# A change to a kernel

A Trainium2 kernel in raw Bass. Each change is traced through the code before it is run; then its result is given, and at the end why.

## The inputs

From the reference program:

~~~python
kernel_name = 'mk_adj_preln_d1_adj_r2_d87f23'
_drawn_inputs = setup_inputs
def setup_inputs(seed: int=0):
    np.random.seed(seed)
    _w = jnp.asarray
    def _rec_inputs():
        import jax
        import jax.numpy as jnp
        _gk = jax.random.key(seed)
        x = -0.0002928 + 1 * jax.random.normal(jax.random.fold_in(_gk, 1), (4096, 512), jnp.float32)
        _a = jax.random.bernoulli(jax.random.fold_in(_gk, 2), 0.000976562, (4096, 4096))
        _a = jnp.logical_or(_a, jnp.swapaxes(_a, -1, -2))
        _a = jnp.logical_or(_a, jnp.eye(4096, dtype=bool))
        _af = _a.astype(jnp.float32)
        adj = _af
        return (x, adj)
    x, adj = _rec_inputs()
    def _L0_gnn_setup():
        import jax, jax.numpy as jnp
        import numpy as np
        import math
        SENT_DIM = 512
        N_SENT = 2048
        key = jax.random.key(seed)
        ks = jax.random.split(key, 8)
        D = SENT_DIM
        s = 1.0 / math.sqrt(D)
        return {'sent_embed': jax.random.normal(ks[0], (N_SENT, D), dtype=jnp.float32), 'adj_tensor': jax.random.randint(ks[1], (N_SENT, N_SENT), 0, 2).astype(jnp.float32), 'W_q': jax.random.uniform(ks[2], (D, D), jnp.float32, -s, s), 'b_q': jax.random.uniform(ks[3], (D,), jnp.float32, -s, s), 'W_k': jax.random.uniform(ks[4], (D, D), jnp.float32, -s, s), 'b_k': jax.random.uniform(ks[5], (D,), jnp.float32, -s, s), 'W_v': jax.random.uniform(ks[6], (D, D), jnp.float32, -s, s), 'b_v': jax.random.uniform(ks[7], (D,), jnp.float32, -s, s)}
    _L0_gnn_all = _L0_gnn_setup()
    _L0_gnn_in = {k: v for k, v in _L0_gnn_all.items() if k in ('W_q', 'b_q', 'W_k', 'b_k', 'W_v', 'b_v')}
    del _L0_gnn_all
    return {'x': x, 'adj': adj, 'L0_gnn_W_q': _L0_gnn_in['W_q'], 'L0_gnn_b_q': _L0_gnn_in['b_q'], 'L0_gnn_W_k': _L0_gnn_in['W_k'], 'L0_gnn_b_k': _L0_gnn_in['b_k'], 'L0_gnn_W_v': _L0_gnn_in['W_v'], 'L0_gnn_b_v': _L0_gnn_in['b_v']}
def setup_inputs(seed=0):
    import zlib
    import numpy as np
    out = dict(_drawn_inputs(seed))
    spreads = {}
    factors = {'L0_gnn_W_q': 5.579,
     'L0_gnn_b_q': 8.0,
     'L0_gnn_W_k': 5.623,
     'L0_gnn_b_k': 8.0,
     'L0_gnn_b_v': 3.31}
    for name, (base, spread) in spreads.items():
        noise = np.random.default_rng([zlib.crc32(name.encode()), seed]).standard_normal(out[name].shape)
        drawn = base * np.exp(spread * noise) if base else spread * noise
        out[name] = jnp.asarray(drawn.astype(out[name].dtype))
    for name, factor in factors.items():
        out[name] = (out[name] * factor).astype(out[name].dtype)
    return out
~~~

## The kernel

This version passes the check below. Parts that the changes do not touch are left out, as marked.

~~~python
from contextlib import ExitStack
import concourse.bass as bass
from concourse import mybir
F32 = mybir.dt.float32
F16 = mybir.dt.float16
I32 = mybir.dt.int32
ALU = mybir.AluOpType
ACT = mybir.ActivationFunctionType
AX_X = mybir.AxisListType.X
ABSMAX = bass.bass_isa.ReduceOp.absmax
LARGEST = bass.bass_isa.ReduceOp.max
TOTAL = bass.bass_isa.ReduceOp.add
P = 128
NODES = 4096
DIM = 512
KC = DIM // P
TILES = NODES // P
QW = 512
QH = QW // 2
QT = QW // P
BLOCKS = NODES // QW
PAIRS = TILES // 2
STEPS = BLOCKS * PAIRS
TURN = 12
QUAD = 4
QUADS = TILES // QUAD
LEAD = 19
# ... lines 28 to 32 left out
V_BUFS = 3
OPS = 7
A11, A12, A22, S1, S2, S3, S4, A21 = range(8)
# ... lines 36 to 47 left out
def adj_preln_attention(nc, x, adj_t, wq, bq, wk, bk, wv_t, bv, out, g_dram, v_dram, h_dram):
    ctx = ExitStack()
    with ctx:
# ... lines 51 to 54 left out
        def sem(name):
            return ctx.enter_context(nc.semaphore(name))
        slots = sb("slots", [P, SLOTS, 2, QW], F32)
        g_buf = sb("g_buf", [P, G_BUFS, 2, OPS, 2, P], F16)
        v_buf = sb("v_buf", [P, V_BUFS, 2, 2, DIM], F16)
# ... lines 60 to 62 left out
        p_buf = sb("p_buf", [P, 5, 2, QW], F16)
        o_rows = sb("o_rows", [P, QUAD, DIM], F32)
# ... lines 65 to 72 left out
        bv_all = sb("bv_all", [P, DIM], F32)
# ... lines 74 to 79 left out
        row_out = sb("row_out", [P, QT], F32)
        u_cols = sb("u_cols", [P, KC], F32)
# ... lines 82 to 98 left out
        root = sb("root", [P, TILES], F32)
        rstd = sb("rstd", [P, TILES], F32)
        shift = sb("shift", [P, TILES], F32)
        newton = sb("newton", [P, QUAD], F32)
        def in_slots(first, count):
            return slots[:, first:first + count, :, :].rearrange("p s t n -> p (s t n)")
        wv_raw = in_slots(6, 2).rearrange("p (k n) -> p k n", k=KC)
        wk_raw = in_slots(8, 2).rearrange("p (k n) -> p k n", k=KC)
        wq_raw = in_slots(10, 2).rearrange("p (k n) -> p k n", k=KC)
        wv_pair = in_slots(16, 2).bitcast(F16).rearrange("p (s k n) -> p s k n", s=2, k=KC)
# ... lines 109 to 114 stand in the diff
        adj_buf = [adj_own[0][:, :, :], adj_own[1][:, :, :],
                   spare[:, 0:2 * QW].rearrange("p (t n) -> p t n", t=2)]
        x_rows = spare[:, 2 * QW:4 * QW].rearrange("p (t n) -> p t n", t=2)
        x_tail = run_min
        p_hi = [p_buf[:, u, :, :] for u in range(3)]
        p_lo = [p_buf[:, 3 + u, :, :] for u in range(2)]
        x_quad = [o_rows[:, :, :],
                  p_buf[:, 0:4, :, :].rearrange("p a t n -> p (a t n)").bitcast(F32).rearrange("p (t n) -> p t n", t=QUAD)]
# ... lines 123 to 125 left out
        u_row = run_min[0:1, 0, :]
        bq_wide = row_acc[:, :].rearrange("p (k n) -> p k n", k=KC)
        a_bank = [pb(f"za{u}", [P, QW]) for u in range(2)]
        b_bank = pb("zb", [P, QW])
        d_bank = pb("zd", [P, QW])
# ... lines 131 to 137 stand in the diff
            return o_bank[3] if t == 1 or t == 3 else o_bank[0] if t == TILES - 1 else o_bank[2]
        wv_loaded = sem("wv_loaded")
# ... lines 140 to 143 left out
        x_first_loaded = [sem(f"x_first_loaded{t}") for t in range(QUAD)]
# ... lines 145 to 149 left out
        v_loaded = [sem(f"v_loaded{u}") for u in range(V_BUFS)]
        h_loaded = [sem(f"h_loaded{u}") for u in range(2)]
        g_stored = [sem(f"g_stored{u}") for u in range(G_OPEN)]
        v_stored = [sem(f"v_stored{u}") for u in range(V_BUFS)]
        h_stored = [sem(f"h_stored{u}") for u in range(3)]
        stored = [sem(f"stored{u}") for u in range(QUAD)]
        ident_zero = sem("ident_zero")
        ident_ready = sem("ident_ready")
# ... lines 158 to 165 left out
        u_row_ready = sem("u_row_ready")
        u_row_copied = sem("u_row_copied")
        m_ready = sem("m_ready")
        u_ready = sem("u_ready")
        u_copied = sem("u_copied")
# ... lines 171 to 189 left out
        h_lo_ready = sem("h_lo_ready")
# ... lines 191 to 196 left out
        g_copied = sem("g_copied")
        s_seq = sem("s_seq")
        g_hi_ready = sem("g_hi_ready")
        g_lo_ready = sem("g_lo_ready")
# ... lines 201 to 210 left out
        m2_copied = sem("m2_copied")
# ... lines 212 to 231 left out
        own_sums_ready = sem("own_sums_ready")
        row_sum_ready = sem("row_sum_ready")
# ... lines 234 to 239 stand in the diff
        def slot(i):
            return slots[:, i % SLOTS, :, :]
        def g_of(i):
            if i < HELD and i % G_OPEN == G_OPEN - 1:
                return g_last
            return g_buf[:, i % G_OPEN if i < HELD else (i - HELD) % G_BUFS, :, :, :, :]
# ... lines 246 to 263 left out
        def seen(i):
            return (PAIRS - 1) * (i // PAIRS) + i % PAIRS
# ... lines 266 to 277 stand in the diff
        PARTS = LATE + 2
        block = ctx.enter_context(nc.Block())
        @block.sync
        def _(sp):
            x_quads = x.rearrange("(g t p) d -> g p t d", t=QUAD, p=P)
            out_quads = out.rearrange("(g t p) d -> g p t d", t=QUAD, p=P)
            def load_x(q):
                if q >= 2:
                    sp.wait_ge(normed, QUAD * (q - 2) + QUAD)
                sp.dma_start(x_quad[q % 2], x_quads[q]).then_inc(x_loaded[q % 2], 16)
# ... lines 288 to 302 left out
            def load_v(n):
                if n < V_BUFS:
                    sp.wait_ge(v_stored[n], 16 * ((PAIRS - 1 - n) // V_BUFS + 1))
                else:
                    sp.wait_ge(o_done, QT * (n - V_BUFS) + QT)
                sp.dma_start(v_buf[:, n % V_BUFS, :, :, :], v_dram[keys_of(n)]).then_inc(v_loaded[n % V_BUFS], 16)
# ... lines 309 to 316 left out
            def load_x_rows(s, a):
                if a == 0 and s > 0:
                    sp.wait_ge(finished, QUAD * s)
                if a == 2:
                    sp.wait_ge(finished, QUAD * s + 2)
                sp.dma_start(x_rows, x_quads[s][:, a:a + 2, :]).then_inc(x_back, 16)
            def store_v(j):
                sp.wait_ge(v_lo_ready, 2 * j + 2)
                sp.dma_start(v_dram[j], v_buf[:, j % V_BUFS, :, :, :]).then_inc(v_stored[j % V_BUFS], 16)
            def store_g(p):
                sp.wait_ge(g_lo_ready, 4 * (p // 2) + 4)
                sp.dma_start(g_dram[p], g_of(p)).then_inc(g_stored[p % G_OPEN], 16)
            def store_h(q):
                sp.wait_ge(h_lo_ready, QUAD * q + QUAD)
                sp.dma_start(h_dram[q], quad_h(q)).then_inc(h_stored[(q - 1) % 3], 16)
            def store_out(s, a):
                sp.wait_ge(finished, QUAD * s + a + 2)
                sp.dma_start(out_quads[s][:, a:a + 2, :], o_rows[:, a:a + 2, :]).then_inc(stored[a // 2], 16)
            for j, b in enumerate((bq, bk)):
                sp.dma_start(b_cols[:, j, :], b.rearrange("(k p) -> p k", p=P),
# ... lines 337 to 346 stand in the diff
                         .rearrange("p o n -> p (o n)")).then_inc(bv_loaded, 16)
            load_x(2)
            load_adj(0)
            load_adj(1)
            for g in range(QUADS + 1):
                if 1 <= g < QUADS:
                    store_h(g)
                if g == QUADS - 1:
                    load_h(1)
                if 1 <= g < QUADS:
# ... lines 357 to 373 left out
            for n in range(-3, STEPS):
# ... lines 375 to 381 left out
                if j == 0 and s + 2 < BLOCKS:
# ... lines 383 to 389 left out
                    load_x_rows(s, 0)
                if s == BLOCKS - 1 and j == 9:
# ... lines 392 to 404 stand in the diff
            nc.gpsimd.memset(ident[:, :], 0.0).then_inc(ident_zero, 1)
            nc.gpsimd.memset(log_p[:, :], LOG_P_SCALE).then_inc(log_ready, 1)
            pool.wait_ge(ident_zero, 1)
            nc.gpsimd.affine_select(out=ident[:, :], in_=ident[:, :], compare_op=ALU.not_equal, fill=1.0,
                                    base=0, pattern=[[-1, P]], channel_multiplier=1
                                    ).then_inc(ident_ready, 1)
# ... lines 411 to 415 left out
            def sum_rows(s):
                pool.wait_ge(row_acc_ready, s + 1)
                pool.wait_ge(floor_ready, min(s + 2, BLOCKS))
# ... lines 419 to 430 left out
        def _(pe):
            def transpose_h(t):
                pe.wait_ge(normed, t + 1)
                if t >= 2:
                    pe.wait_ge(h_lo_ready, t - 1)
                if 2 <= t < QUAD + 2:
                    pe.wait_ge(h_kept, t - 1)
                for k in range(KC):
                    mm = pe.transpose(hT_bank[t % 2][:, k, :], normal[t % 2][:, k * P:(k + 1) * P], ident[:, :])
                mm.then_inc(hT_ready, 1)
            def project_v(t):
                pe.wait_ge(h_lo_ready, t + 1)
# ... lines 443 to 445 left out
                elif t == 0:
                    pe.wait_ge(u_copied, 1)
# ... lines 448 to 452 left out
                span = slice(t % QUAD * P, (t % QUAD + 1) * P)
                for k in range(KC):
                    for m, (a, b) in enumerate(HI_LO):
                        mm = pe.matmul(v_bank(t)[:, :], h[:, a, k, span], wv_pair[:, b, k, :],
                                       start=(k == 0 and m == 0), stop=(k == KC - 1 and m == 2))
                mm.then_inc(v_ready, 1)
            def project_g(q, i):
                pe.wait_ge(h_lo_ready, QUAD * q + QUAD)
# ... lines 461 to 472 stand in the diff
                return [[block_h(s)[:, b, 2 * half + j, cols * QH:(cols + 1) * QH] for j in range(2)] for b in range(2)]
            def of_t(s, k):
                return [[block_t(s)[:, b, k, j, :] for j in range(2)] for b in range(2)]
            def product(i, bank, op, right, fresh):
                for j in range(2):
                    for m, (a, b) in enumerate(HI_LO):
                        mm = pe.matmul(bank[:, 0:QH], g_of(i)[:, a, op, j, :], right[b][j],
                                       start=(fresh and j == 0 and m == 0), stop=(j == 1 and m == 2),
                                       skip_group_check=not fresh)
                return mm
            def scores(i, piece):
                s, j = i // PAIRS, i % PAIRS
                a = a_bank[i % 2]
                if piece == 0:
                    if s == 0:
                        pe.wait_ge(g_lo_ready, 4 * (i // 2) + 3 + i % 2)
# ... lines 489 to 496 left out
                    product(i, a, A11, of_h(s, 0, 0), True).then_inc(m1_ready, 1)
                    if i >= 1:
                        pe.wait_ge(m2_copied, i)
                    product(i, b_bank, A12, of_h(s, 1, 0), True).then_inc(zb_ready, 1)
                if piece == 1:
# ... lines 502 to 504 left out
                    product(i, a, S2, of_t(s, T2), False).then_inc(u2_ready, 1)
                    if i >= 1:
                        pe.wait_ge(d_copied, i)
                    product(i, d_bank, S3, of_t(s, T3), True).then_inc(zd_ready, 1)
                if piece == 2:
                    pe.wait_ge(u2_copied, i + 1)
                    product(i, a, S1, of_t(s, T1), False).then_inc(u4_ready, 1)
                    pe.wait_ge(m7_copied, i + 1)
                    product(i, d_bank, A22, of_t(s, T4), False).then_inc(zd_ready, 1)
                if piece == 3:
                    pe.wait_ge(u4_copied, i + 1)
                    product(i, a, S4, of_h(s, 1, 1), False).then_inc(c12_ready, 1)
            def weigh_v(n, t):
                s, j = n // PAIRS, n % PAIRS
                if t == 0:
                    pe.wait_ge(p_hi_ready, n + 1)
                    pe.wait_ge(p_lo_ready, n + 1)
                    pe.wait_ge(v_loaded[n % V_BUFS], 16 * (n // V_BUFS + 1))
# ... lines 523 to 533 stand in the diff
                    if d == 0:
                        pe.wait_ge(wq_loaded[e], 16)
                    mm = pe.matmul(m_bank[d][:, :], wk_raw[:, e, d * P:(d + 1) * P], wq_raw[:, e, :],
                                   start=(e == 0), stop=(e == KC - 1))
                mm.then_inc(m_ready, 1)
# ... lines 539 to 542 left out
            for e in range(KC):
                pe.wait_ge(wk_loaded[e], 16)
# ... lines 545 to 564 stand in the diff
                g, i = k // QUAD, k % QUAD
# ... lines 566 to 572 left out
                elif 1 <= g <= QUADS:
# ... lines 574 to 587 left out
            pe.wait_ge(v_lo_ready, TILES)
            pe.wait_ge(g_copied, KC * QUADS)
# ... lines 590 to 611 left out
        def _(act):
            def square_root(q):
                act.wait_ge(var_ready, q + 1)
                span = slice(q * QUAD, (q + 1) * QUAD)
                nc.scalar.activation(root[:, span], var_eps[:, span], ACT.Sqrt).then_inc(root_ready, 1)
# ... lines 617 to 623 left out
            def high_h(t):
# ... lines 625 to 629 left out
                nc.scalar.copy(quad_h(q)[:, 0, :, t % QUAD * P:(t % QUAD + 1) * P], hT_bank[t % 2][:, :, :]
                               ).then_inc(h_hi_ready, 1)
            def high_v(t):
                j = t // 2
                act.wait_ge(v_ready, t + 1)
                if j >= V_BUFS:
                    act.wait_ge(v_stored[j % V_BUFS], 16 * (j // V_BUFS))
                nc.scalar.copy(v_buf[:, j % V_BUFS, t % 2, 0, :], v_bank(t)[:, :]).then_inc(v_hi_ready, 1)
# ... lines 638 to 647 stand in the diff
                    pair = 2 * q + u
                    act.wait_ge(s_seq, 4 * (2 * q + j) + 4)
# ... lines 650 to 656 stand in the diff
                    act.wait_ge(v_ready, TILES)
# ... lines 658 to 662 left out
                stage = first_t_stage if s == 0 else o_rows
                nc.scalar.copy(block_t(s)[:, 0, k, :, :].rearrange("p j n -> p (j n)"), stage[:, k, :]
# ... lines 665 to 678 left out
            def copy_m2(i):
                act.wait_ge(zb_ready, i + 1)
                nc.scalar.activation(mm_tmp[:, 1, :], b_bank[:, 0:QH], ACT.Copy, scale=kappa[:, 0:1]
                                     ).then_inc(m2_copied, 1)
# ... lines 683 to 706 left out
            def exp(n):
                act.wait_ge(lowered, n + 1)
                nc.scalar.activation(slot(n), slot(n), ACT.Exp, bias=log_p[:, 0:1], scale=-UNIT
                                     ).then_inc(p_ready, 1)
            def high_p(n):
                act.wait_ge(p_ready, n + 1)
                if n >= 3:
                    act.wait_ge(o_done, QT * (n - 3) + QT)
                nc.scalar.copy(p_hi[n % 3], slot(n)).then_inc(p_hi_ready, 1)
            def copy_o(s, t):
                act.wait_ge(o_done, QT * (PAIRS * s + PAIRS - 1) + t + 1)
                if s > 0:
                    act.wait_ge(stored[t // 2], 16 * s)
                act.wait_ge(t_lo_ready, KC * min(s + 2, BLOCKS))
                nc.scalar.copy(o_rows[:, t, :], o_bank[t][:, :]).then_inc(o_copied, 1)
# ... lines 722 to 725 left out
            def high_m(k):
                act.wait_ge(scales_ready, 2)
                nc.scalar.activation(m_pair[:, 0, k, :], m_bank[k][:, :], ACT.Copy, scale=up[1][:, 0:1]
                                     ).then_inc(m_hi_ready, 1)
            def keep_h(t):
                act.wait_ge(h_lo_ready, t + 1)
# ... lines 732 to 757 stand in the diff
                g, i = k // QUAD, k % QUAD
# ... lines 759 to 785 left out
                if g + 1 < QUADS:
                    high_h(k + QUAD)
# ... lines 788 to 803 stand in the diff
                    nc.scalar.activation(exp_first[:, :], log_p[:, :], ACT.Exp)
# ... lines 805 to 818 left out
            copy_m1(LEAD)
            exp(0)
            copy_u4(LEAD - 1)
            copy_d(LEAD - 1)
            high_p(0)
            copy_m2(LEAD)
            copy_c12(LEAD - 1)
            copy_u2(LEAD)
            copy_m7(LEAD)
            exp(1)
# ... lines 829 to 836 stand in the diff
                more = n + LEAD < STEPS
                soon = n + 2 < STEPS
                final = j == PAIRS - 1 and s == BLOCKS - 2
                if n + LEAD - 1 < STEPS:
                    copy_c12(n + LEAD - 1)
                if j == 0 and s >= 1:
                    copy_o(s - 1, 3)
                if more:
                    copy_m1(n + LEAD)
# ... lines 846 to 852 stand in the diff
                    copy_o(s, 1)
# ... lines 854 to 860 stand in the diff
                        high_t(s + 2, 0)
# ... lines 862 to 865 left out
                        high_t(s + 2, 3)
# ... lines 867 to 873 stand in the diff
                    if not final:
# ... lines 875 to 878 left out
        def _(dve):
# ... lines 880 to 887 left out
            def magnitude(k):
                dve.wait_ge(mag_reduced, k + 1)
                link(v.tensor_reduce(top[k][:, :], mag_all[k][:, :], AX_X, ALU.max))
                link(v.tensor_scalar(top[k][:, :], top[k][:, :], TINY, None, ALU.max))
                link(v.tensor_scalar(up_inv[k][:, :].bitcast(I32), top[k][:, :].bitcast(I32), EXPONENT, None,
                                     ALU.bitwise_and))
                link(v.tensor_scalar(up_inv[k][:, :], up_inv[k][:, :], 1.0 / HEADROOM[k], None, ALU.mult))
                v.reciprocal(up[k][:, :], up_inv[k][:, :]).then_inc(scales_ready, 1)
                dve.wait_ge(scales_ready, k + 1)
            def row_stats(t):
                q = t // QUAD
                if q == 0:
                    dve.wait_ge(x_first_loaded[t], 16)
                elif t % QUAD == 0:
                    dve.wait_ge(x_loaded[q % 2], 16 * ((q + 1) // 2))
                    dve.wait_ge(aggregated, QUAD * q)
                v.bn_stats(stats[:, t % QUAD, :], x_quad[q % 2][:, t % QUAD, :]).then_inc(stats_ready, 1)
# ... lines 905 to 909 left out
            def quad_var(q):
                span = slice(q * QUAD, (q + 1) * QUAD)
                dve.wait_ge(aggregated, QUAD * q + QUAD)
                v.tensor_copy(mean[:, span], mean_var[:, :, 0])
                v.tensor_scalar(var_eps[:, span], mean_var[:, :, 1], EPS, None, ALU.add).then_inc(var_ready, 1)
            def quad_rstd(q):
                span = slice(q * QUAD, (q + 1) * QUAD)
                r = rstd[:, span]
                dve.wait_ge(root_ready, q + 1)
                v.reciprocal(r, root[:, span]).then_inc(newton_seq, 1)
                dve.wait_ge(newton_seq, 4 * q + 1)
                v.tensor_tensor(newton[:, :], r, r, ALU.mult).then_inc(newton_seq, 1)
                dve.wait_ge(newton_seq, 4 * q + 2)
                v.scalar_tensor_tensor(out=newton[:, :], in0=newton[:, :], scalar=-0.5, in1=var_eps[:, span],
                                       op0=ALU.mult, op1=ALU.mult).then_inc(newton_seq, 1)
                dve.wait_ge(newton_seq, 4 * q + 3)
                v.scalar_tensor_tensor(out=r, in0=newton[:, :], scalar=1.5, in1=r,
                                       op0=ALU.add, op1=ALU.mult).then_inc(newton_seq, 1)
                dve.wait_ge(newton_seq, 4 * q + 4)
                v.scalar_tensor_tensor(out=shift[:, span], in0=mean[:, span], scalar=-1.0, in1=r,
                                       op0=ALU.mult, op1=ALU.mult).then_inc(rstd_ready, 1)
            def row_dot(t):
                dve.wait_ge(normed, t + 1)
                dve.wait_ge(w_copied, 1)
                if t:
                    dve.wait_ge(dots_done, t)
                v.scalar_tensor_tensor(out=dot_waste[:, :], in0=normal[t % 2], scalar=0.0, in1=w_all,
                                       op0=ALU.max, op1=ALU.mult, accum_out=dots[:, t:t + 1]).then_inc(dots_done, 1)
            def key_terms(q):
                span = slice(q * QUAD, (q + 1) * QUAD)
# ... lines 940 to 943 left out
            def low_h(t):
                h = quad_h(t // QUAD)
                span = slice(t % QUAD * P, (t % QUAD + 1) * P)
                dve.wait_ge(h_hi_ready, t + 1)
                v.tensor_tensor(h[:, 1, :, span], hT_bank[t % 2][:, :, :], h[:, 0, :, span], ALU.subtract
                                ).then_inc(h_lo_ready, 1)
            def low_v(t):
                dst = v_buf[:, t // 2 % V_BUFS, t % 2, :, :]
# ... lines 952 to 974 stand in the diff
                b11, b12, b21, b22 = [h_keep[:, 2 * half:2 * half + 2, cols * QH:(cols + 1) * QH]
                                      for half in range(2) for cols in range(2)]
                if k == T1:
                    dve.wait_ge(h_kept, QUAD)
                    ins = v.tensor_tensor(stage[:, T1, :, :], b12, b11, ALU.subtract)
                if k == T3:
                    ins = v.tensor_tensor(stage[:, T3, :, :], b22, b12, ALU.subtract)
# ... lines 982 to 988 left out
            def combine_t(s, part):
                stage = o_rows[:, :, :].rearrange("p k (j n) -> p k j n", j=2)
                h, done = block_h(s), 8 * s - 4
                def whole(half, cols):
                    return [h[:, b, 2 * half:2 * half + 2, cols * QH:(cols + 1) * QH] for b in range(2)]
                if part == 0:
                    dve.wait_ge(h_loaded[s % 2], 16 * h_loads(s))
                    if s == 1:
                        dve.wait_ge(normed, TILES - QUAD)
                    if s >= 3:
                        dve.wait_ge(stored[0], 16 * (s - 2))
                    hi, lo = whole(0, 0)
                    v.tensor_tensor(stage[:, T1, :, :], hi, lo, ALU.add).then_inc(t_seq, 1)
                    hi, lo = whole(0, 1)
                    v.tensor_tensor(stage[:, T3, :, :], hi, lo, ALU.add).then_inc(t_seq, 1)
                if part == 1:
                    if s >= 3:
                        dve.wait_ge(stored[1], 16 * (s - 2))
                    dve.wait_ge(t_seq, done + 2)
# ... lines 1008 to 1010 left out
                    v.tensor_tensor(stage[:, T2, :, :], hi, lo, ALU.add).then_inc(t_seq, 1)
                if part == 2:
                    dve.wait_ge(t_seq, done + 4)
# ... lines 1014 to 1017 left out
                if part == 3:
                    hi, lo = whole(1, 0)
                    v.tensor_tensor(stage[:, T4, :, :], hi, lo, ALU.add).then_inc(t_seq, 1)
                    dve.wait_ge(t_seq, done + 7)
                    v.tensor_tensor(stage[:, T4, :, :], stage[:, T4, :, :], stage[:, T2, :, :], ALU.subtract
                                    ).then_inc(t_seq, 1)
            def low_t(s, k):
                stage = first_t_stage if s == 0 else o_rows
                t = block_t(s)[:, :, k, :, :].rearrange("p s j n -> p s (j n)")
                dve.wait_ge(t_hi_ready, KC * s + k + 1)
                v.tensor_tensor(t[:, 1, :], stage[:, k, :], t[:, 0, :], ALU.subtract).then_inc(t_lo_ready, 1)
            def add_c11(i):
                dve.wait_ge(m1_copied, i + 1)
                dve.wait_ge(m2_copied, i + 1)
# ... lines 1032 to 1051 left out
            def see_min(i):
                j = i % PAIRS
                dve.wait_ge(negated, i + 1)
                if j == 1:
                    if i >= PAIRS:
                        dve.wait_ge(half_min_ready, i // PAIRS)
                    v.tensor_tensor(run_min[:, :, :], slot(i - 1), slot(i), ALU.min).then_inc(min_seen, 1)
                elif j > 1:
                    dve.wait_ge(min_seen, seen(i - 1))
                    v.tensor_tensor(run_min[:, :, :], run_min[:, :, :], slot(i), ALU.min).then_inc(min_seen, 1)
# ... lines 1062 to 1091 left out
            def halve_acc(s):
# ... lines 1093 to 1095 left out
                v.tensor_tensor(row_acc[:, :], acc[:, 0, :], acc[:, 1, :], ALU.add).then_inc(row_acc_ready, 1)
            def row_gain(s):
# ... lines 1098 to 1102 left out
                v.tensor_reduce(row_sum[:, :], sums, AX_X, ALU.add).then_inc(row_sum_ready, 1)
# ... lines 1104 to 1108 left out
            def add_bias(s, t):
                dve.wait_ge(row_out_ready, s + 1)
                dve.wait_ge(bv_loaded, 16)
                if s < BLOCKS - 1:
                    dve.wait_ge(o_copied, QT * s + t + 1)
                else:
                    dve.wait_ge(o_done, QT * (STEPS - 1) + t + 1)
                    dve.wait_ge(stored[t // 2], 16 * s)
                v.scalar_tensor_tensor(out=o_rows[:, t, :], in0=o_rows[:, t, :] if s < BLOCKS - 1 else o_bank[t][:, :],
                                       scalar=row_out[:, t:t + 1], in1=bv_all[:, :],
                                       op0=ALU.mult, op1=ALU.add).then_inc(biased, 1)
            def add_x(s, a, b, rows):
                dve.wait_ge(biased, QUAD * s + b)
                part = o_rows[:, a:b, :]
                v.scalar_tensor_tensor(out=part, in0=part, scalar=0.0, in1=rows,
                                       op0=ALU.max, op1=ALU.add).then_inc(finished, b - a)
# ... lines 1125 to 1127 left out
            def low_m(k):
                dve.wait_ge(m_hi_ready, k + 1)
                v.scalar_tensor_tensor(out=m_pair[:, 1, k, :], in0=m_bank[k][:, :], scalar=up[1][:, 0:1],
                                       in1=m_pair[:, 0, k, :], op0=ALU.mult, op1=ALU.subtract
                                       ).then_inc(m_lo_ready, 1)
            def low_wv(k):
                dve.wait_ge(wv_hi_ready, k + 1)
                v.scalar_tensor_tensor(out=wv_pair[:, 1, k, :], in0=wv_raw[:, k, :], scalar=up[0][:, 0:1],
                                       in1=wv_pair[:, 0, k, :], op0=ALU.mult, op1=ALU.subtract
                                       ).then_inc(wv_lo_ready, 1)
# ... lines 1138 to 1142 left out
            v.tensor_tensor(bias_product[:, :], b_cols[:, 0, :], b_cols[:, 1, :], ALU.mult).then_inc(bias_product_ready, 1)
            dve.wait_ge(bias_product_ready, 1)
            v.tensor_reduce(bias_part[:, :], bias_product[:, :], AX_X, ALU.add).then_inc(bias_part_ready, 1)
            for t in range(QUAD):
                row_stats(t)
# ... lines 1148 to 1150 left out
            quad_rstd(0)
            row_dot(0)
# ... lines 1153 to 1176 stand in the diff
            link(v.tensor_scalar(mag[1][:, KC:KC + 1], mag[1][:, KC:KC + 1], 1.0 / DIM, None, ALU.mult))
            largest_m(0)
# ... lines 1179 to 1182 left out
            for k in range(PARTS):
                g, i = k // QUAD, k % QUAD
                whole, half = opening_pair(k - 2), opening_pair(k - 1)
# ... lines 1186 to 1192 stand in the diff
                if i == 2 and 1 <= g <= QUADS:
                    combine_g(g - 1, 0)
                if i == 0 and 2 <= g <= QUADS + 1:
# ... lines 1196 to 1200 left out
                if i == 2 and 1 <= g <= QUADS:
# ... lines 1202 to 1204 left out
                if g + 1 < QUADS:
# ... lines 1206 to 1208 left out
                elif half >= 0:
                    add_c11(half)
                if whole >= 0:
                    weigh(whole)
                if k == 0:
# ... lines 1214 to 1230 stand in the diff
                if k == 5:
                    combine_first_t(T2)
# ... lines 1233 to 1235 left out
                    low_t(0, 2 * (k - 6) + 1)
                if k == LATE + 1:
# ... lines 1238 to 1246 stand in the diff
                if i == 3 and g + 1 < QUADS:
                    key_terms(g + 1)
            late = PAIRS - 2
            add_c11(late)
            see_min(late - 1)
# ... lines 1252 to 1275 left out
            lower(1)
            weigh(PAIRS + 1)
# ... lines 1278 to 1290 stand in the diff
                i = n + LEAD
                more, scored = i < STEPS, i - 1 < STEPS
                if first:
# ... lines 1294 to 1307 left out
                if lowered_by(n - 1) < lowered_by(n) == STEPS - 1:
                    add_up(STEPS - 1)
                    halve_acc(s)
                if j == PAIRS - 2 and s + 1 < BLOCKS:
# ... lines 1312 to 1315 left out
                    add_c11(i)
                if s >= 1 and j in (1, 3):
# ... lines 1318 to 1324 stand in the diff
                if s >= 1 and j == 6:
                    dve.wait_ge(x_back, 16 * (2 * (s - 1) + 2))
                    add_x(s - 1, 2, 4, x_rows)
                if s + 2 < BLOCKS:
# ... lines 1329 to 1333 left out
                if first:
                    lower(n + 2)
# ... lines 1336 to 1348 stand in the diff
    import concourse.bacc as _bacc
    from concourse import mybir as _mybir
    from concourse.bass_utils import run_bass_kernel_spmd as _run
    laid = {name: _np.asarray(inputs[name]) for name in _INS}
    laid["adj"] = laid["adj"].reshape(BLOCKS, QW, PAIRS, 2, P).transpose(0, 2, 4, 3, 1)
# ... lines 1354 to 1367 left out
~~~

## The check

Each version is built for the chip and then run in the instruction-level simulator with its race detector on. The run must end, and the outputs must be finite and agree with the reference within bounds. A version can fail by a data race, a semaphore race, a deadlock, NaN or inf, wrong values, a read of memory that it has not written, or a refusal by the build. The simulator fills memory that was never written with NaN and refuses most reads of bytes that still belong to an earlier tile.

## Change 1, to the kernel above

~~~diff
--- before.py
+++ after.py
@@ -109,6 +109,8 @@
         m_pair = in_slots(18, 2).bitcast(F16).rearrange("p (s k n) -> p s k n", s=2, k=KC)
         g_stage = in_slots(14, 2).rearrange("p (o u n) -> p o u n", o=8, u=2)
         h_keep = in_slots(2, 2).rearrange("p (k n) -> p k n", k=KC)
+        g_stages = [g_stage, p_buf[:, 0:4, :, :].rearrange("p a t n -> p (a t n)").bitcast(F32)
+                    .rearrange("p (o u n) -> p o u n", o=8, u=2)]
         first_t_stage = in_slots(4, 2).rearrange("p (k n) -> p k n", k=KC)
         quad_third = in_slots(12, 2).bitcast(F16).rearrange("p (s k n) -> p s k n", s=2, k=KC)
         g_last = spare[:, :].bitcast(F16)[:, 0:2 * OPS * 2 * P].rearrange("p (s o j n) -> p s o j n", s=2, o=OPS, j=2)
@@ -131,7 +133,6 @@
         o_bank = [pb(f"o{t}", [P, DIM]) for t in range(QT)]
         m_bank = [a_bank[0], a_bank[1], b_bank, d_bank]
         hT_bank = [o_bank[u][:, :].rearrange("p (k n) -> p k n", k=KC) for u in range(2)]
-        gT_bank = o_bank[3]
         w_bank, u_bank = o_bank[3], o_bank[2][:, 0:KC]
         u_row_bank = d_bank[0:1, :]
         def v_bank(t):
@@ -234,6 +235,7 @@
         inv_ready = sem("inv_ready")
         row_out_ready = sem("row_out_ready")
         o_done = sem("o_done")
+        o_half_done = sem("o_half_done")
         o_copied = sem("o_copied")
         biased = sem("biased")
         finished = sem("finished")
@@ -266,12 +268,20 @@
         def lowered_by(n):
             j = n - (STEPS - PAIRS)
             return min(n + 2 + (j >= 6) + (j >= 10), STEPS - 1)
+        def seen_by(n):
+            return PAIRS + n if n < 4 else PAIRS + 5 if n == 4 else n + LEAD - 1
         def added(i):
             return (PAIRS - 1) * (i // PAIRS) + max(i % PAIRS, 1)
         def opening_pair(k):
             g, i = k // QUAD, k % QUAD
             pair = 2 * (g - 2) + i // 2
             return pair if i % 2 == 1 and 0 <= pair < PAIRS else -1
+        def late_quad(q):
+            return q >= QUADS - 2
+        def gT_bank(q, i):
+            return o_bank[1] if late_quad(q) and i % 2 == 1 else o_bank[3]
+        def stage_of(q, j):
+            return g_stages[j if late_quad(q) else 0]
         def v_tile(k):
             return k if k < TILES - 2 else TILES - 2 + k - LATE if k >= LATE else -1
         LATE = QUAD * (QUADS + 1)
@@ -337,10 +347,9 @@
                              allow_slow_non_contiguous=True).then_inc(bias_loaded, 16)
             for e in range(KC):
                 sp.dma_start(wk_raw[:, e, :], wk[e * P:(e + 1) * P, :]).then_inc(wk_loaded[e], 16)
+                sp.dma_start(x_quad[0][:, e, :], x_quads[0][:, e, :]).then_inc(x_first_loaded[e], 16)
             for e in range(KC):
                 sp.dma_start(wq_raw[:, e, :], wq[e * P:(e + 1) * P, :]).then_inc(wq_loaded[e], 16)
-            for t in range(QUAD):
-                sp.dma_start(x_quad[0][:, t, :], x_quads[0][:, t, :]).then_inc(x_first_loaded[t], 16)
             sp.dma_start(wv_raw, wv_t.rearrange("(k p) n -> p k n", p=P)).then_inc(wv_loaded, 16)
             load_x(1)
             sp.dma_start(bv_all[:, :], bv.rearrange("(o n) -> o n", o=1).partition_broadcast(P)
@@ -392,13 +401,17 @@
                     sp.wait_ge(half_min_ready, BLOCKS)
                     sp.dma_start(x_tail[:, :, :], x_quads[s][:, 2:4, :]).then_inc(x_tail_back, 16)
             last = BLOCKS - 1
-            for t in range(QT):
+            for t in range(QT - 1):
                 sp.wait_ge(finished, QUAD * last + t + 1)
                 sp.dma_start(out_quads[last][:, t, :], o_rows[:, t, :]).then_inc(stored[t], 16)
+            for c in range(2):
+                cols = slice(c * DIM // 2, (c + 1) * DIM // 2)
+                sp.wait_ge(finished, QUAD * last + QT + c)
+                sp.dma_start(out_quads[last][:, QT - 1, cols], o_rows[:, QT - 1, cols]).then_inc(stored[QT - 1], 16)
             sp.wait_ge(stored[0], 16 * BLOCKS)
             sp.wait_ge(stored[1], 16 * BLOCKS)
             sp.wait_ge(stored[2], 16)
-            sp.wait_ge(stored[3], 16)
+            sp.wait_ge(stored[3], 32)
         @block.gpsimd
         def _(pool):
             nc.gpsimd.memset(zeros[:, :], 0.0).then_inc(zeros_ready, 1)
@@ -461,12 +474,15 @@
                 pe.wait_ge(m_lo_ready, KC)
                 if q == 0 and i == 0:
                     pe.wait_ge(v_lo_ready, 4)
+                elif late_quad(q) and i > 0:
+                    pe.wait_ge(h_lo_ready, TILES)
+                    pe.wait_ge(g_copied, KC * q + i - 1)
                 else:
                     pe.wait_ge(g_copied, KC * q + i)
                 h, c = quad_h(q), CHUNK_ORDER[i]
                 for k in range(KC):
                     for m, (a, b) in enumerate(HI_LO):
-                        mm = pe.matmul(gT_bank[:, :], m_pair[:, a, k, c * P:(c + 1) * P], h[:, b, k, :],
+                        mm = pe.matmul(gT_bank(q, i)[:, :], m_pair[:, a, k, c * P:(c + 1) * P], h[:, b, k, :],
                                        start=(k == 0 and m == 0), stop=(k == KC - 1 and m == 2))
                 mm.then_inc(gT_ready, 1)
             def of_h(s, half, cols):
@@ -523,11 +539,19 @@
                 if j == 0 and s > 0:
                     pe.wait_ge(o_copied, QT * (s - 1) + t + 1)
                 span = slice(t * P, (t + 1) * P)
-                for kt in range(2):
-                    for m, (a, b) in enumerate(((p_hi[n % 3], 0), (p_hi[n % 3], 1), (p_lo[n % 2], 0))):
-                        mm = pe.matmul(o_bank[t][:, :], a[:, kt, span], v_buf[:, n % V_BUFS, kt, b, :],
-                                       start=(j == 0 and kt == 0 and m == 0),
-                                       stop=(j == PAIRS - 1 and kt == 1 and m == 2))
+                pieces = ((o_bank[t][:, :], 0, DIM),)
+                if s == BLOCKS - 1 and t == QT - 1:
+                    pieces = ((o_bank[t][:, 0:DIM // 2], 0, DIM // 2), (b_bank[:, 0:DIM // 2], DIM // 2, DIM))
+                if n == STEPS - PAIRS and t == QT - 1:
+                    pe.wait_ge(m2_copied, STEPS)
+                for bank, c, d in pieces:
+                    for kt in range(2):
+                        for m, (a, b) in enumerate(((p_hi[n % 3], 0), (p_hi[n % 3], 1), (p_lo[n % 2], 0))):
+                            mm = pe.matmul(bank, a[:, kt, span], v_buf[:, n % V_BUFS, kt, b, c:d],
+                                           start=(j == 0 and kt == 0 and m == 0),
+                                           stop=(j == PAIRS - 1 and kt == 1 and m == 2))
+                    if n == STEPS - 1 and d < DIM:
+                        mm.then_inc(o_half_done, 1)
                 mm.then_inc(o_done, 1)
             def product_m(d):
                 for e in range(KC):
@@ -545,20 +569,20 @@
                 mm = pe.matmul(w_bank[:, :], bq_wide[:, e, :], wk_raw[:, e, :], start=(e == 0), stop=(e == KC - 1))
             mm.then_inc(w_ready, 1)
             product_m(0)
+            pe.wait_ge(ident_ready, 1)
+            transpose_h(0)
+            transpose_h(1)
             for e in range(KC):
                 mm = pe.matmul(u_row_bank, b_cols[:, 1, e:e + 1], wq_raw[:, e, :],
                                start=(e == 0), stop=(e == KC - 1))
             mm.then_inc(u_row_ready, 1)
-            pe.wait_ge(ident_ready, 1)
-            transpose_h(0)
-            transpose_h(1)
+            transpose_h(2)
+            transpose_h(3)
             product_m(1)
             pe.wait_ge(u_row_copied, 1)
             for d in range(KC):
                 mm = pe.transpose(u_bank[:, d:d + 1], u_row[:, d * P:(d + 1) * P], ident[0:1, 0:1])
             mm.then_inc(u_ready, 1)
-            transpose_h(2)
-            transpose_h(3)
             product_m(2)
             product_m(3)
             for k in range(PARTS):
@@ -638,10 +662,14 @@
             def copy_g(q, i):
                 c = CHUNK_ORDER[i]
                 act.wait_ge(gT_ready, KC * q + i + 1)
-                act.wait_ge(g_lo_ready, 4 * q + 2 * (i // 2))
-                to = g_stage[:, A11:A21 + 1:A21 - A11, :, :] if i % 2 == 0 else g_stage[:, A12:A22 + 1, :, :]
+                if late_quad(q) and q == QUADS - 1:
+                    act.wait_ge(g_lo_ready, 4 * q + 2 * (i // 2) - 2)
+                elif not late_quad(q) or i // 2 == 0:
+                    act.wait_ge(g_lo_ready, 4 * q + 2 * (i // 2))
+                stage = stage_of(q, i // 2)
+                to = stage[:, A11:A21 + 1:A21 - A11, :, :] if i % 2 == 0 else stage[:, A12:A22 + 1, :, :]
                 nc.scalar.activation(to.rearrange("p t u n -> p u t n"),
-                                     gT_bank[:, :].rearrange("p (u t n) -> p u t n", u=2, t=2),
+                                     gT_bank(q, i)[:, :].rearrange("p (u t n) -> p u t n", u=2, t=2),
                                      ACT.Identity, bias=u_cols[:, c:c + 1], scale=1.0).then_inc(g_copied, 1)
             def high_g(q, j):
                 for u in range(2):
@@ -650,7 +678,7 @@
                     if j == 0 and pair >= G_OPEN:
                         act.wait_ge(c12_ready, pair - G_OPEN + 1)
                         act.wait_ge(g_stored[pair % G_OPEN], 16 * (pair // G_OPEN))
-                    nc.scalar.copy(g_of(pair)[:, 0, :, j, :], g_stage[:, 0:OPS, u, :]).then_inc(g_hi_ready, 1)
+                    nc.scalar.copy(g_of(pair)[:, 0, :, j, :], stage_of(q, j)[:, 0:OPS, u, :]).then_inc(g_hi_ready, 1)
             def high_t(s, k):
                 if s == 1:
                     act.wait_ge(gT_ready, KC * QUADS)
@@ -732,26 +760,26 @@
                 nc.scalar.copy(h_keep[:, :, t * P:(t + 1) * P], hT_bank[t % 2][:, :, :]).then_inc(h_kept, 1)
             act.wait_ge(zeros_ready, 1)
             nc.scalar.activation(root_first[:, :], zeros[:, 0:1], ACT.Sqrt)
+            square_root(0)
             act.wait_ge(w_ready, 1)
             nc.scalar.copy(w_all, w_bank[:, :]).then_inc(w_copied, 1)
-            square_root(0)
             normalise(0)
             normalise(1)
             high_h(0)
             high_h(1)
             normalise(2)
             normalise(3)
-            act.wait_ge(u_row_ready, 1)
-            nc.scalar.copy(u_row, u_row_bank).then_inc(u_row_copied, 1)
             keep_h(0)
             keep_h(1)
             high_h(2)
             high_h(3)
+            keep_h(2)
+            keep_h(3)
+            act.wait_ge(u_row_ready, 1)
+            nc.scalar.copy(u_row, u_row_bank).then_inc(u_row_copied, 1)
             act.wait_ge(wv_loaded, 16)
             for k in range(KC):
                 high_wv(k)
-            keep_h(2)
-            keep_h(3)
             square_root(1)
             normalise(4)
             for k in range(PARTS):
@@ -788,16 +816,14 @@
                 if k in (5, 6):
                     high_t(0, 2 * (k - 5))
                     high_t(0, 2 * (k - 5) + 1)
-                if k == 7:
-                    square_root(3)
                 if k + QUAD + 1 < TILES:
                     normalise(k + QUAD + 1)
-                if k in (1, 2):
-                    high_m(2 * k - 2)
-                    high_m(2 * k - 1)
+                if k in (2, 3):
+                    high_m(2 * k - 4)
+                    high_m(2 * k - 3)
                 if not between and 1 <= g <= QUADS:
                     copy_g(g - 1, i)
-                if i == 2 and g + 2 < QUADS and g != 1:
+                if i == 2 and g + 2 < QUADS:
                     square_root(g + 2)
                 if k == LATE - 3:
                     act.wait_ge(log_ready, 1)
@@ -829,8 +855,6 @@
             high_p(1)
             copy_u4(LEAD)
             copy_d(LEAD)
-            exp(2)
-            high_p(2)
             for n in range(1, STEPS):
                 s, j = n // PAIRS, n % PAIRS
                 first = j == PAIRS - 2 and s + 1 < BLOCKS
@@ -846,7 +870,9 @@
                     copy_m2(n + LEAD)
                 if final:
                     copy_o(s, 0)
-                if soon and not first:
+                if n == 1:
+                    exp(2)
+                elif soon and not first:
                     for m in range(lowered_by(n - 1) + 1, lowered_by(n) + 1):
                         exp(m)
                 if final:
@@ -854,7 +880,9 @@
                 if more:
                     copy_u2(n + LEAD)
                     copy_m7(n + LEAD)
-                if soon and not first:
+                if n == 1:
+                    high_p(2)
+                elif soon and not first:
                     high_p(n + 2)
                 if s + 2 < BLOCKS:
                     if j == 9:
@@ -867,7 +895,7 @@
                 if more:
                     copy_u4(n + LEAD)
                     copy_d(n + LEAD)
-                if first:
+                if first or n == 1:
                     exp(n + 2)
                     high_p(n + 2)
                 if j == PAIRS - 1 and 0 <= s < BLOCKS - 1:
@@ -952,23 +980,23 @@
                 dve.wait_ge(v_hi_ready, t + 1)
                 v.tensor_tensor(dst[:, 1, :], v_bank(t)[:, :], dst[:, 0, :], ALU.subtract).then_inc(v_lo_ready, 1)
             def combine_g(q, j):
-                done = 4 * (2 * q + j)
+                done, stage = 4 * (2 * q + j), stage_of(q, j)
                 dve.wait_ge(g_copied, KC * q + 2 * j + 2)
-                v.tensor_tensor(g_stage[:, S1, :, :], g_stage[:, A21, :, :], g_stage[:, A22, :, :], ALU.add
+                v.tensor_tensor(stage[:, S1, :, :], stage[:, A21, :, :], stage[:, A22, :, :], ALU.add
                                 ).then_inc(s_seq, 1)
-                v.tensor_tensor(g_stage[:, S3, :, :], g_stage[:, A11, :, :], g_stage[:, A21, :, :], ALU.subtract
+                v.tensor_tensor(stage[:, S3, :, :], stage[:, A11, :, :], stage[:, A21, :, :], ALU.subtract
                                 ).then_inc(s_seq, 1)
                 dve.wait_ge(s_seq, done + 1)
-                v.tensor_tensor(g_stage[:, S2, :, :], g_stage[:, S1, :, :], g_stage[:, A11, :, :], ALU.subtract
+                v.tensor_tensor(stage[:, S2, :, :], stage[:, S1, :, :], stage[:, A11, :, :], ALU.subtract
                                 ).then_inc(s_seq, 1)
                 dve.wait_ge(s_seq, done + 3)
-                v.tensor_tensor(g_stage[:, S4, :, :], g_stage[:, A12, :, :], g_stage[:, S2, :, :], ALU.subtract
+                v.tensor_tensor(stage[:, S4, :, :], stage[:, A12, :, :], stage[:, S2, :, :], ALU.subtract
                                 ).then_inc(s_seq, 1)
             def low_g(q, j):
                 for u in range(2):
                     g = g_of(2 * q + u)
                     dve.wait_ge(g_hi_ready, 4 * q + 2 * j + u + 1)
-                    v.tensor_tensor(g[:, 1, :, j, :], g_stage[:, 0:OPS, u, :], g[:, 0, :, j, :], ALU.subtract
+                    v.tensor_tensor(g[:, 1, :, j, :], stage_of(q, j)[:, 0:OPS, u, :], g[:, 0, :, j, :], ALU.subtract
                                     ).then_inc(g_lo_ready, 1)
             def combine_first_t(k):
                 stage = first_t_stage.rearrange("p k (j n) -> p k j n", j=2)
@@ -1153,24 +1181,24 @@
             row_dot(1)
             low_h(0)
             low_h(1)
+            row_dot(2)
+            row_dot(3)
             dve.wait_ge(wv_loaded, 16)
             for k in range(KC):
                 last = largest(mag[0][:, k:k + 1], wv_raw[:, k, :])
             last.then_inc(mag_ready, 1)
-            row_dot(2)
-            row_dot(3)
-            magnitude(0)
             low_h(2)
             low_h(3)
-            dve.wait_ge(u_ready, 1)
-            v.tensor_copy(u_cols[:, :], u_bank).then_inc(u_copied, 1)
-            for k in range(KC):
-                low_wv(k)
+            magnitude(0)
             for t in range(QUAD, 2 * QUAD):
                 row_stats(t)
             for t in range(QUAD, 2 * QUAD):
                 aggregate(t)
             quad_var(1)
+            for k in range(KC):
+                low_wv(k)
+            dve.wait_ge(u_ready, 1)
+            v.tensor_copy(u_cols[:, :], u_bank).then_inc(u_copied, 1)
             dve.wait_ge(u_copied, 1)
             link(largest(mag[1][:, KC:KC + 1], u_cols[:, :]))
             quad_rstd(1)
@@ -1186,7 +1214,7 @@
                 seen_pair = opening_pair(k - 3)
                 if whole >= 0:
                     add_c2(whole)
-                if i == 3 and g + 2 < QUADS and g != 1:
+                if i == 3 and g + 2 < QUADS:
                     quad_rstd(g + 2)
                 if k < QUAD:
                     low_v(k)
@@ -1214,17 +1242,15 @@
                     magnitude(1)
                     v.tensor_scalar(kappa[:, :], up_inv[1][:, :], SCALE / UNIT, None, ALU.mult).then_inc(kappa_ready, 1)
                     link(v.tensor_scalar(u_cols[:, :], u_cols[:, :], up[1][:, 0:1], None, ALU.mult))
-                if k == 7:
-                    quad_rstd(3)
                 if k + QUAD < TILES:
                     row_dot(k + QUAD)
                 if whole >= 0:
                     negate(whole)
                 if seen_pair >= 0:
                     see_min(seen_pair)
-                if k in (1, 2):
-                    low_m(2 * k - 2)
-                    low_m(2 * k - 1)
+                if k in (2, 3):
+                    low_m(2 * k - 4)
+                    low_m(2 * k - 3)
                 if k == 4:
                     combine_first_t(T1)
                     combine_first_t(T3)
@@ -1238,9 +1264,13 @@
                     low_v(v_tile(k))
                 if 29 <= k < 33:
                     combine_t(1, k - 29)
-                if (i == 1 and g != 1 or k == 6) and g + 2 < QUADS:
+                if g < 2 and i < 2:
+                    row_stats(QUAD * (g + 2) + 2 * i)
+                    row_stats(QUAD * (g + 2) + 2 * i + 1)
+                if g >= 2 and i == 1 and g + 2 < QUADS:
                     for t in range(QUAD):
                         row_stats(QUAD * (g + 2) + t)
+                if i == 1 and g + 2 < QUADS:
                     for t in range(QUAD):
                         aggregate(QUAD * (g + 2) + t)
                     quad_var(g + 2)
@@ -1278,13 +1308,11 @@
             add_c11(LEAD)
             negate(PAIRS + 1)
             low_p(1)
-            see_min(PAIRS + 1)
             add_c2(LEAD)
             lower(2)
             weigh(LEAD - 1)
             negate(LEAD - 1)
             add_up(1)
-            see_min(LEAD - 1)
             for n in range(1, STEPS):
                 s, j = n // PAIRS, n % PAIRS
                 first = j == PAIRS - 2 and s + 1 < BLOCKS
@@ -1318,7 +1346,8 @@
                     add_bias(s - 1, j - 1)
                     add_bias(s - 1, j)
                 if scored:
-                    see_min(i - 1)
+                    for m in range(seen_by(n - 1) + 1, seen_by(n) + 1):
+                        see_min(m)
                 if s >= 1 and j == 2:
                     dve.wait_ge(x_back, 16 * (2 * (s - 1) + 1))
                     add_x(s - 1, 0, 2, x_rows)
@@ -1336,13 +1365,25 @@
                 if more:
                     add_c2(i)
             last = BLOCKS - 1
-            for t in range(QT):
+            for t in range(QT - 1):
                 add_bias(last, t)
                 if t == 0:
                     dve.wait_ge(x_back, 16 * (2 * last + 1))
                 if t == 2:
                     dve.wait_ge(x_tail_back, 16)
                 add_x(last, t, t + 1, (x_rows if t < 2 else x_tail)[:, t % 2:t % 2 + 1, :])
+            t = QT - 1
+            for c in (0, DIM // 2):
+                if c == 0:
+                    dve.wait_ge(o_half_done, 1)
+                else:
+                    dve.wait_ge(o_done, QT * STEPS)
+                part, cols = o_rows[:, t, c:c + DIM // 2], slice(c, c + DIM // 2)
+                v.scalar_tensor_tensor(out=part, in0=o_bank[t][:, cols] if c == 0 else b_bank[:, 0:DIM // 2], scalar=row_out[:, t:t + 1],
+                                       in1=bv_all[:, cols], op0=ALU.mult, op1=ALU.add).then_inc(biased, 1)
+                dve.wait_ge(biased, QUAD * last + t + 1 + (c > 0))
+                v.scalar_tensor_tensor(out=part, in0=part, scalar=0.0, in1=x_tail[:, 1, cols],
+                                       op0=ALU.max, op1=ALU.add).then_inc(finished, 1)
 _INS = ["x", "adj", "L0_gnn_W_q", "L0_gnn_b_q", "L0_gnn_W_k", "L0_gnn_b_k", "L0_gnn_W_v", "L0_gnn_b_v"]
 def kernel(**inputs):
     import numpy as _np
~~~

### Trace

**Step 1. Hunks in order.**
- `g_stages` adds a second stage over `p_buf[:, 0:4]`.
- `gT_bank` becomes a function: `o_bank[1]` for odd `i` in late quads, otherwise `o_bank[3]`.
- `o_half_done`, `seen_by`, `late_quad` and `stage_of` are new.
- The x quad 0 rows load between the wk rows.
- The last output tile is stored in two halves, and `stored[3]` is waited to 32.
- `project_g` gets new waits.
- `weigh_v` splits tile 3 of block 7 over `o_bank[3]` and `b_bank`.
- The PE, ACT and DVE openings are reordered.
- `copy_g`, `high_g`, `combine_g` and `low_g` use the staged buffer.
- `high_m`/`low_m` move one step later; the statistics and square root of quad 3 move earlier.
- exp(2), high_p(2), exp(3) and high_p(3) move to n=1.
- `see_min` is deferred, and the DVE tail is split.

**Step 2. Size of the new stage.** `p_buf[:, 0:4]` holds 4·2·512 = 4096 fp16, which is 2048 fp32. The view "(o u n)" with o=8, u=2 gives n=128. `g_stage` has the same 2048 over two slots. No SBUF is added.

**Step 3. Does stage 1 overwrite x quad 7?** `x_quad[1]` occupies the same bytes and last holds quad 7. The first stage 1 write is copy_g(6,2), which waits for `gT_ready` 27. project_g(6,2) waits `pe.wait_ge(h_lo_ready, TILES)`. That count needs low_h(31), then high_h(31), transpose_h(31) and `normed` 32. The row statistics precede `normed` through var, root and rstd. Every reader of quad 7 is therefore finished, and the quad's load is finished too.

**Step 4. Reuse of the two stages.** low_g(q,j) leaves `g_lo_ready` at 4q+2j+2.
- q=6, j=0 waits for 24, which is after (5,1), the last user of stage 0.
- q=6, j=1 has no earlier stage 1 user.
- q=7, j=0 waits 28-2 = 26, which is after (6,0).
- q=7, j=1 waits 30-2 = 28, which is after (6,1).

`combine_g` writes S1 to S4 only after `g_copied` 4q+2j+2, so it inherits these waits. `low_g` follows `g_hi_ready`, so the ACT reads are covered as well.

**Step 5. Does high_p(0) overwrite stage 1 too early?** p_hi[0..2] and p_lo[0] lie there. High_p(0) needs `p_ready`, and exp(0) needs `lowered`. The floor covers all sixteen pairs of block 0. Scores of pair 15 wait for `g_lo_ready` 4·7+4 = 32, which is low_g(7,1). The floor's own code is partly left out, but `sum_rows` and `half_min_ready` show its place. DVE also issues lower(0) after low_g(7,1). This closes.

**Step 6. PSUM banks in the late quads.** `o_bank[1]` is hT bank 1. The wait for `h_lo_ready` 32 means that low_h(31) has read it, and high_h before that. project_g(6,1) waits `g_copied` 24; i=2 waits 25, so bank 3 has been read for i=0; i=3 waits 26, so bank 1 has been read for i=1. q=7, i=0 waits 28. The printed arm of `v_bank` returns banks 3, 0 and 2, never 1. weigh_v starts after `pe.wait_ge(g_copied, KC * QUADS)`. In time, low_h(31) belongs to k=27 and project_g(6,1) to k=29, so the new wait closes no cycle in the printed lines.

**Step 7. The opening reorder: is there a cycle?**
- ACT square_root(0) needs only DVE quad_var(0).
- PE transposes 2 and 3 need `normed` 3 and 4, `h_lo_ready` 1 and 2, and `h_kept` 1 and 2. ACT issues normalise 2 and 3 and keep_h 0 and 1 before high_h(2).
- DVE low_h 0 and 1 stand before row_dot(2).
- keep_h(2) and keep_h(3) need low_h 2 and 3. DVE reaches those after `wv_loaded`, a plain DMA.
- The u_row copy follows keep_h(3); PE waits for it only after product_m(1). product_m(3) writes `d_bank` after that wait, so the u row has been read.
- DVE magnitude(0) releases high_wv, quad_var(1) releases square_root(1), and low_wv follows high_wv.

Nothing waits in a circle.

**Step 8. Quad 3 statistics.** row_stats(8) at k=0 needs `aggregated` 8, which is done before the loop, and x quad 2, whose load waits `normed` 4. row_stats(12) at k=4 needs `aggregated` 12 (k=1) and `x_loaded[1]` 32. load_x(3) waits `normed` 8, which normalise(7) gives at ACT k=2. The SP line that issues load_x(3) is left out; store_h(1), if ahead of it, needs low_h(7) at k=3, still earlier. quad_var(3) at k=5, square_root(3) at k=6 and quad_rstd(3) at k=7 are in order for normalise(12) at k=7. low_m(2) and low_m(3) at k=3 come before project_g(0,0) at k=4.

**Step 9. exp and high_p at n=1.** The sequence is exp(2), high_p(2), then exp(3), high_p(3). n=2 continues with exp(4), since `lowered_by(1)` is 3. None is doubled or lost. high_p(3) waits `o_done` 4, from weigh_v(0), which needs only earlier p.

**Step 10. see_min coverage.** `seen_by(0)` is 16. n=1 takes 17, n=2 takes 18, n=3 takes 19, n=4 takes 20 and 21, n=5 takes 22 and 23, n=6 takes 24, which is i-1 again. At n=109 it is 127. `min_seen` keeps its order. Pair 17 uses slots 16 and 17, which are not lowered until the next block's floor.

**Step 11. The split last tile.** Is `b_bank` free at n=112? Scores end at i=127, that is n=108, and `pe.wait_ge(m2_copied, STEPS)` makes the last printed reader, `copy_m2`, complete. The two groups lie in different banks; the Trainium skill's PSUM page says that a starting matmul clears the bits of its whole bank, so separate banks are what keeps the sums intact. start falls at j=0, stop at j=15 in each. `o_half_done` is incremented once, by the first half's last matmul, so DVE reads `o_bank[3]` while PE writes `b_bank`: no collision. The second half waits `o_done` 512. Each DVE instruction has one PSUM tensor input.

**Step 12. Tail counts.** `biased` waits are 28+4 = 32, then 33. `finished` reaches 31 after t=2, then 32 and 33; SP waits 32 and 33. The store of o_rows row 3 of block 6 is covered by the `stored[1]` wait of 112 in add_bias(7,2), and `row_out_ready` by the earlier tiles. `stored[3]` receives two DMAs of 16 and is only waited at the full 32, so partial completions cannot satisfy it early.

**Step 13. Weighing.** No fault was found. The riskiest new access is copy_g(6,2) writing `p_buf` over x quad 7, closed by `pe.wait_ge(h_lo_ready, TILES)`; next is `b_bank` as accumulator, closed by the `m2_copied` wait. The residue is left-out SP and DVE ordering around k=4 to 7. The forecast is a pass.

Verdict before the run: it passes the check (chance of passing: 86 in 100).

### Result

The version passed the check.

## Why change 1 passed

A near version failed with a data race:

~~~text
PsumBankConflict: PSUM bank conflict (core 0): DVE READ(o3) and the earlier PE WRITE(o3) both use PSUM bank 7, partitions 0-31, and nothing orders them: the earlier instruction is PE instruction #9387 and engine DVE is only synchronized with PE instructions through #9381.
Prior Instruction I-12150 :  PE Matmult out=[dt.float32@o3_set+256:[[512, 128], [1, 256]]] in=[dt.float16@v_buf_set+3328:[[6144, 128], [1, 256]], dt.float16@p_buf_set+4992:[[5120, 128], [1, 128]]] start_tensor_calc=False stop_tensor_calc=True tile_size=(128, 128) tile_position=(0, 0)  update:S[o_done]++1
[cut]
~~~

From that version to this one:

~~~diff
--- before.py
+++ after.py
@@ -540,15 +540,16 @@
                     pe.wait_ge(o_copied, QT * (s - 1) + t + 1)
                 span = slice(t * P, (t + 1) * P)
-                halves = ((0, DIM),)
-                if n == STEPS - 1 and t == QT - 1:
-                    halves = ((0, DIM // 2), (DIM // 2, DIM))
-                for c, d in halves:
+                pieces = ((o_bank[t][:, :], 0, DIM),)
+                if s == BLOCKS - 1 and t == QT - 1:
+                    pieces = ((o_bank[t][:, 0:DIM // 2], 0, DIM // 2), (b_bank[:, 0:DIM // 2], DIM // 2, DIM))
+                if n == STEPS - PAIRS and t == QT - 1:
+                    pe.wait_ge(m2_copied, STEPS)
+                for bank, c, d in pieces:
                     for kt in range(2):
                         for m, (a, b) in enumerate(((p_hi[n % 3], 0), (p_hi[n % 3], 1), (p_lo[n % 2], 0))):
-                            mm = pe.matmul(o_bank[t][:, c:d], a[:, kt, span], v_buf[:, n % V_BUFS, kt, b, c:d],
+                            mm = pe.matmul(bank, a[:, kt, span], v_buf[:, n % V_BUFS, kt, b, c:d],
                                            start=(j == 0 and kt == 0 and m == 0),
-                                           stop=(j == PAIRS - 1 and kt == 1 and m == 2),
-                                           skip_group_check=len(halves) > 1)
-                    if d < DIM:
+                                           stop=(j == PAIRS - 1 and kt == 1 and m == 2))
+                    if n == STEPS - 1 and d < DIM:
                         mm.then_inc(o_half_done, 1)
                 mm.then_inc(o_done, 1)
@@ -1379,5 +1380,5 @@
                     dve.wait_ge(o_done, QT * STEPS)
                 part, cols = o_rows[:, t, c:c + DIM // 2], slice(c, c + DIM // 2)
-                v.scalar_tensor_tensor(out=part, in0=o_bank[t][:, cols], scalar=row_out[:, t:t + 1],
+                v.scalar_tensor_tensor(out=part, in0=o_bank[t][:, cols] if c == 0 else b_bank[:, 0:DIM // 2], scalar=row_out[:, t:t + 1],
                                        in1=bv_all[:, cols], op0=ALU.mult, op1=ALU.add).then_inc(biased, 1)
                 dve.wait_ge(biased, QUAD * last + t + 1 + (c > 0))
~~~

The easiest place to break is the last output tile, where DVE starts on the first half while PE is still multiplying the second. `o_half_done` orders only the first half's matmuls. In the near version both halves stood in `o_bank[t]`. The message names the pair: the DVE read of `o3`, and PE #9387 writing `o3_set+256`, the second half's columns, with update `o_done`. DVE was synchronized only through #9381, six matmuls earlier, which is one half's 2·3 matmuls. Different columns of one bank still conflict. The message reports this, and the PSUM page says that disjoint columns in one bank and quadrant collide.

Here the second piece is `(b_bank[:, 0:DIM // 2], DIM // 2, DIM)`, and DVE reads it only after `dve.wait_ge(o_done, QT * STEPS)`, 512. The split covers all sixteen pairs of block 7, so `b_bank` accumulates its own group from j=0. `pe.wait_ge(m2_copied, STEPS)` at n=112 lets the last `copy_m2` read finish before that bank is reused. What a version without that wait would do is not run.

On a chip. No chip run of this version is shown, and a pass in the simulator leaves that open.

The trace in hindsight. The forecast was right. One detail of step 1 proves false: exp(3) and high_p(3) already stood at n=1 and only move to a later place in it; Step 11 decided it: it gave `b_bank` a free bank through the `m2_copied` wait of 128 and saw that DVE reads `o_bank[3]` while PE writes the other bank. The recount of steps 4, 6, 10 and 12 agrees: stage waits 24, 26 and 28, copy waits 24, 25 and 26, `seen_by` 16 to 24, final waits 32 and 33. Step 5 rested on left-out floor and `lower` code, step 8 on a guess about where SP issues `load_x(3)`, and step 10 on the unprinted floor ordering. The pass settles those doubts for the simulator only.

To carry over. When a split lets one engine read half of a PSUM tile early, check that the matmuls still running write another bank or quadrant, since disjoint columns in one bank and quadrant still conflict. Then check that the borrowed bank's last reader is waited for before its first write.
